# A change to a kernel

A Trainium2 kernel in Tile. Each change is traced through the code before it is run; then its result is given, and at the end why.

## The inputs

From the reference program:

~~~python
kernel_name = 'mk_adj_preln_d4_adj_128_3893f7'
~~~

The reference program's inputs, by name, type and shape:

~~~text
x: float32 [2708, 128]
adj: float32 [2708, 2708]
L1_gnn_msg_w: float32 [128, 256]
L1_gnn_msg_b: float32 [128]
L1_gnn_upd_w: float32 [128, 256]
L1_gnn_upd_b: float32 [128]
L1_gnn_ln_w: float32 [128]
L1_gnn_ln_b: float32 [128]
L2_gnn_W_msg: float32 [128, 128]
L2_gnn_b_msg: float32 [128]
L2_gnn_W_ih: float32 [384, 128]
L2_gnn_W_hh: float32 [384, 128]
L2_gnn_b_ih: float32 [384]
L2_gnn_b_hh: float32 [384]
L3_gnn_ff0_w: float32 [2, 128, 128]
L3_gnn_ff1_w: float32 [2, 128, 128]
L3_gnn_attn_w: float32 [2, 256]
L3_gnn_g1: float32 [128]
L3_gnn_b1: float32 [128]
L3_gnn_g2: float32 [128]
L3_gnn_b2: float32 [128]
~~~

## The kernel

This version passes the check below. Parts that the changes do not touch are left out, as marked.

~~~python
from contextlib import ExitStack
import concourse.bass as bass
import concourse.tile as tile
from concourse import mybir
from concourse._compat import with_exitstack
from concourse.masks import make_identity
F32 = mybir.dt.float32
BF16 = mybir.dt.bfloat16
AF = mybir.ActivationFunctionType
ALU = mybir.AluOpType
AX = mybir.AxisListType
U16 = mybir.dt.uint16
# ... lines 13 to 15 left out
P = 128
N = 2708
D = 128
NT = (N + P - 1) // P
FULL = N // P
TAIL = N - FULL * P
CH = 512
# ... lines 23 to 31 left out
GROUPS = [(t, min(4, NT - t)) for t in range(0, NT, 4)]
LIMIT = 30.0
def size(t):
    return min(P, N - t * P)
# ... lines 36 to 38 left out
def listed_layers(ctx: ExitStack, tc: tile.TileContext, x, adj, w, out, flag):
    nc = tc.nc
    const = ctx.enter_context(tc.tile_pool(name="const", bufs=1))
    small = ctx.enter_context(tc.tile_pool(name="small", bufs=3))
# ... lines 43 to 45 left out
    def bank(name):
        return ps.tile([P, CH], F32, tag="ps", name=name)
    xs = const.tile([P, NT, D], F32, name="xs")
    h = const.tile([P, NT, D], F32, name="hs")
    adjT = dram.tile([P, NT, N], F32, name="adjT")
    nc.vector.memset(xs[:, NT - 1, :], 0.0)
    nc.sync.dma_start(xs[:, 0:4, :], x[0 : 4 * P, :].rearrange("(t p) d -> p t d", p=P))
    def load_rest():
        for t, k in ((4, 8), (12, FULL - 12)):
            nc.sync.dma_start(xs[:, t : t + k, :], x[t * P : (t + k) * P, :].rearrange("(t p) d -> p t d", p=P))
        nc.sync.dma_start(xs[0:TAIL, FULL, :], x[FULL * P : N, :])
    ident = const.tile([P, P], F32, name="ident")
    make_identity(nc, ident)
    waiting = []
    def load(pool, name):
        t = pool.tile(list(w[name].shape), F32, name=name)
        waiting.append((t, w[name], {}))
        return t
    def load_columns(pool, name):
        k = w[name].shape[0] // P
        t = pool.tile([P, k], F32, name=name)
        waiting.append((t, w[name].rearrange("(k p) -> p k", p=P), dict(allow_slow_non_contiguous=True)))
# ... lines 68 to 74 left out
    def moments(src, name, pool=small):
        k = len(src)
        st = pool.tile([P, k, 6], F32, name=name + "_st")
        mv = pool.tile([P, k, 2], F32, name=name + "_mv")
        r = pool.tile([P, 4, k], F32, name=name + "_r")
        for q in range(k):
            nc.vector.bn_stats(st[:, q, :], src[q])
            nc.vector.bn_aggr(mv[:, q, :], st[:, q, :])
        nc.vector.tensor_scalar(r[:, 3, :], mv[:, :, 1], EPS, None, ALU.add)
        nc.gpsimd.tensor_tensor(r[:, 0, :], r[:, 3, :], minus_half[:, 0:k], ALU.pow)
        return mv, r
    def factors(mv, r):
        rstd, shift, tmp, ve = (r[:, q, :] for q in range(4))
        nc.vector.tensor_tensor(tmp, rstd, rstd, ALU.mult)
        nc.vector.tensor_tensor(tmp, tmp, ve, ALU.mult)
        nc.vector.tensor_scalar(tmp, tmp, -0.5, 1.5, ALU.mult, ALU.add)
        nc.vector.tensor_tensor(rstd, rstd, tmp, ALU.mult)
        nc.vector.scalar_tensor_tensor(shift, mv[:, :, 0], -1.0, rstd, op0=ALU.mult, op1=ALU.mult)
        return rstd, shift
    def scale_rows(dst, src, rstd, shift, func):
        for q in range(len(src)):
            nc.scalar.activation(dst[q], src[q], func, bias=shift[:, q : q + 1], scale=rstd[:, q : q + 1])
    def tiles_of(v, t, k):
        return [v[:, t + q, :] for q in range(k)]
    def span(t, k):
        return t * P, min(k * P, N - t * P)
    def turn(dst, p, rows, k, first=0, copy=None):
        for q in range(k):
            m = size(first + q)
            nc.tensor.transpose(p[:, q * P : q * P + m], rows(q)[0:m, :], ident[0:m, 0:m])
        n = span(first, k)[1]
        (copy or nc.vector.tensor_copy)(dst, p[:, 0:n])
    late = ctx.enter_context(tc.tile_pool(name="late", bufs=1))
    lists = ExitStack()
    keep = lists.enter_context(tc.tile_pool(name="keep", bufs=1))
# ... lines 110 to 121 left out
    nc.gpsimd.iota(count, [[1, P]], base=0, channel_multiplier=0, allow_small_or_imprecise_dtypes=True)
# ... lines 123 to 125 left out
    nc.gpsimd.tensor_copy(ident_h, ident)
    part = keep.tile([P, 1], F32, name="part")
    nc.gpsimd.iota(part, [[0, 1]], base=0, channel_multiplier=1, allow_small_or_imprecise_dtypes=True)
    before = keep.tile([P, P], BF16, name="before")
# ... lines 130 to 162 left out
    def turn_rows(g):
        t, k = GROUPS[g]
        c, n = span(t, k)
        turn(hT[:, c : c + n], bank("p_h1"), lambda q: h[:, t + q, :], k, t, nc.scalar.copy)
    def blocks_of(g):
        return 4 * g, min(4, NB - 4 * g)
    def destinations(g):
        b0, bn = blocks_of(g)
        p = bank("p_d")
# ... lines 172 to 183 left out
    def take_lead(g, rest=None):
        state["r", g] = []
        for src, dst, q0, q1, k in state.pop(("d", g)):
            r = (d_rest if rest is None else rest)[0:k, q0:q1, :]
            nc.vector.tensor_tensor(r, src, dst[0], ALU.subtract)
            state["r", g].append((r, dst))
# ... lines 190 to 193 left out
    def sum_rows(g):
        t, k = GROUPS[g]
        for q in range(t, t + k):
            junk = pool.tile([P, D], F32, name="junk")
            nc.scalar.activation(junk, xs[:, q, :], AF.Copy, accum_out=flat[:, 0, q : q + 1])
# ... lines 199 to 202 left out
    def sum_squares(g):
        t, k = GROUPS[g]
        for q in range(t, t + k):
            junk = pool.tile([P, D], F32, name="junk")
            nc.scalar.activation(
                junk, xs[:, q, :], AF.Square, bias=flat[:, 0, q : q + 1], accum_out=flat[:, 1, q : q + 1]
# ... lines 209 to 219 left out
    def normal_rows(dst, g, rstd=None, shift=None):
        t, k = GROUPS[g]
        for q in range(k):
            r, b = (flat[:, 2, t : t + k], flat[:, 0, t : t + k]) if rstd is None else (rstd, shift)
            scale_rows([dst[:, t + q, 0:D]], [xs[:, t + q, :]], r[:, q : q + 1], b[:, q : q + 1], AF.Relu)
# ... lines 225 to 233 left out
    marked = l0.enter_context(tc.tile_pool(name="l0n", bufs=8))
    turned = l0.enter_context(tc.tile_pool(name="l0t", bufs=5))
# ... lines 236 to 240 left out
    last_sums = lastp.tile([D, P + TAIL], F32, name="sums5")
# ... lines 242 to 271 left out
    def list_cut(c, s, n):
# ... lines 273 to 275 left out
        for b in range(4 * c, min(4 * c + 4, NB)):
            if b == n:
                units.append((b, nears.pop(n)[0:m, 0:m]))
# ... lines 279 to 289 left out
    def work_cut(c, s, between=()):
        steps = iter(between)
        g0, gk = GROUPS[s]
        t0, tk = GROUPS[c]
# ... lines 294 to 296 left out
        if s == 0:
            accs[c] = sump.tile([P, CH], F32, name="sums")
        dgs = []
        if c == s:
            for q in range(gk):
                m = size(g0 + q)
                e = (g0 + q) * P - lo
                dgs.append(marked.tile([P, P], F32, name="dg", bufs=4))
                nc.gpsimd.tensor_tensor(dgs[q][0:m, 0:m], a[0:m, q, e : e + m], ident[0:m, 0:m], ALU.mult)
        def products(n):
            m, w = size(n), span(t0, tk)[1]
            nc.tensor.matmul(
                accs[c][:, 0:w], h0[0:m, n, :], a[0:m, n - g0, t0 * P - lo : t0 * P - lo + w],
# ... lines 310 to 312 left out
        js = list(range(t0, t0 + tk))
        held = []
        turns = [js[q : q + 2] for q in range(0, tk, 2)] if gk < 4 == tk else [[j] for j in js]
        for js in turns:
            p = turnp.tile([P, CH], F32, name="p_T")
            k, n = size(js[0]), len(js)
            for i, j in enumerate(js):
                for q in range(gk):
                    m, e = size(g0 + q), j * P - lo
                    nc.tensor.transpose(
                        p[0:k, i * iw + q * P : i * iw + q * P + m], a[0:m, q, e : e + k], ident[0:m, 0:m]
                    )
            if not held:
                aT = turned.tile([P, 2 * CH], F32, name="aT")
            for i, j in enumerate(js):
# ... lines 328 to 333 left out
            if k < P or size(js[-1] + 1) < P or (len(held) + n) * iw > 2 * CH or js[-1] == t0 + tk - 1:
                j, n = held[0], len(held)
                written.append((
# ... lines 337 to 339 left out
            for _ in range(2 if c == 0 else 1):
# ... lines 341 to 343 left out
        for _ in steps:
# ... lines 345 to 347 left out
        for q, dg in enumerate(dgs):
# ... lines 349 to 362 left out
    def turn_sums(g):
        t, k = GROUPS[g]
        p = sums_p[g] = bank("p_s0")
        for q in range(k):
            m = size(t + q)
            nc.tensor.transpose(p[0:m, q * P : (q + 1) * P], sums_T[g][:, q * P : q * P + m], ident)
    def sums_of(g, q):
        return sums_p[g][:, q * P : (q + 1) * P]
    def spread(g):
        t, k = GROUPS[g]
        part_x = pool.tile([P, 4, D], F32, bufs=1, name="part_x")
        for q in range(k):
            nc.scalar.activation(part_x[:, q, :], sums_of(g, q), AF.Identity, scale=inv[:, t + q : t + q + 1])
            if q == k - 1:
                nc.gpsimd.tensor_tensor(xs[:, t : t + k, :], xs[:, t : t + k, :], part_x[:, 0:k, :], ALU.add)
            yield
    def add(g):
        t, k = GROUPS[g]
        invert(g)
        for q in range(k):
            m = size(t + q)
            nc.vector.scalar_tensor_tensor(
                xs[0:m, t + q, :], sums_of(g, q)[0:m, :], inv[0:m, t + q : t + q + 1], xs[0:m, t + q, :],
                op0=ALU.mult, op1=ALU.add,
            )
    def measure(g):
        state["m", g] = moments(tiles_of(xs, *GROUPS[g]), "n4")
    def rows(g):
        t, k = GROUPS[g]
        scale_rows(tiles_of(h, t, k), tiles_of(xs, t, k), *factors(*state.pop(("m", g))), AF.Relu)
# ... lines 393 to 397 left out
    nc.vector.tensor_scalar(offdiag, ident, -1.0, 1.0, ALU.mult, ALU.add)
    state["m", -1] = moments(tiles_of(xs, 0, 4), "n4")
# ... lines 400 to 486 left out
    def select_rows(t):
        sel = (selpool if t % 4 else opener).tile([P, NB, E], BF16, name="sel")
        compare(sel, ends4, ALU.is_ge)
        state[t] = dict(sel=sel, ys=[])
# ... lines 491 to 499 left out
    def fetch(t, half):
# ... lines 501 to 503 left out
            st["line"] = own_tile(t, [P, HP], F32, "line")
        if t == 0:
            y = bank("y0")[:, 0 : HB * C].rearrange("p (b c) -> p b c", c=C)
# ... lines 507 to 516 left out
        st["ys"].append(y)
    def place(t):
        st = state[t]
        lead = st["lead"]
        slot = own_tile(t, [P, NB], F32, "slot")
# ... lines 522 to 530 left out
        for half, y in enumerate(st.pop("ys")):
# ... lines 532 to 566 left out
    def project(k):
        p = projected[k] = bank("p_s") if k else sump.tile([P, CH], F32, name="sums")
# ... lines 569 to 590 left out
    for i, (c, s) in enumerate(order):
        g0, gk = GROUPS[s]
        list_cut(c, s, g0)
        if i == 0:
            state["f", 0] = factors(*state.pop(("m", -1)))
            list_cut(c, s, g0 + 1)
            state["m", 1] = moments(tiles_of(xs, *GROUPS[1]), "n4")
            list_cut(c, s, g0 + 2)
            state["f", 1] = factors(*state.pop(("m", 1)))
# ... lines 600 to 637 left out
        if c == LAST - 1:
            if s == 1:
                ranked = rank(0, FIRST, bank("p_r"))
# ... lines 641 to 654 left out
            if s == LAST - 1:
# ... lines 656 to 658 left out
                for _ in lift(LAST):
# ... lines 660 to 676 left out
    for _ in lift(LAST - 1):
# ... lines 678 to 683 left out
    waiting.append((upd_wT, w["upd_wT"], {}))
    for v, name in ((upd_b, "upd_b"), (ln_w, "ln_w"), (ln_b, "ln_b")):
        waiting.append((v, w[name].partition_broadcast(P), {}))
    W_msgT, W_ihT, W_hhT = load(late, "W_msgT"), load(late, "W_ihT"), load(late, "W_hhT")
    b_msg, b_ih, b_hh = load_columns(late, "b_msg"), load_columns(late, "b_ih"), load_columns(late, "b_hh")
    ff0T, ff0, ff1T = load(late, "ff0T"), load(late, "ff0"), load(late, "ff1T")
    attn = load_columns(late, "attn")
    gain1, shift1, gain2, shift2 = (load_columns(late, v) for v in ("g1", "b1", "g2", "b2"))
# ... lines 692 to 695 left out
    def late_weights():
# ... lines 697 to 700 left out
        for k in range(2):
            p = bank("p_w")[:, 0:2]
# ... lines 703 to 705 left out
    with (
        tc.tile_pool(name="l1i", bufs=2, reuse_waits="tile") as work,
        tc.tile_pool(name="l1w", bufs=1, reuse_waits="tile") as once,
        tc.tile_pool(name="l1s", bufs=3, reuse_waits="tile") as selpool,
        tc.tile_pool(name="l1b", bufs=3, reuse_waits="tile") as three,
        tc.tile_pool(name="l1y", bufs=2, space=PSUM, reuse_waits="tile") as ypool,
        tc.tile_pool(name="l1m", bufs=2, space=PSUM, reuse_waits="tile") as mpool,
        tc.tile_pool(name="l1p", bufs=1, space=PSUM, reuse_waits="tile") as acc,
        tc.tile_pool(name="l1r", bufs=1, space=PSUM, reuse_waits="tile") as rpool,
    ):
        def count_rows(t):
            some = work.tile([P, NB, S], BF16, name="some")
# ... lines 718 to 720 left out
        def load_late(t):
# ... lines 722 to 728 left out
            for i, (n, b) in enumerate(units):
                state["late", t].append((n, b, cols[0 : size(n), i, 0 : width(b)]))
            i = 0
            while i < len(units):
                n, b = units[i]
                k = 1
                while i + k < len(units) and units[i + k] == (n, b + k) and width(b + k) == JB:
# ... lines 736 to 749 left out
        def list_late(t, first, last):
            units = state.get(("late", t), [])[first:last]
# ... lines 752 to 757 left out
        def load_wide():
            cols = work.tile([P, AT_ONCE * JB + N - LAST * CH], F32, name="cols_a")
            cols = state["wide"] = cols[:, 0 : AT_ONCE * JB].rearrange("p (b e) -> p b e", e=JB)
            for i, (b, k) in enumerate(pieces):
                nc.sync.dma_start(
                    cols[i * TAIL : (i + 1) * TAIL, 0:k, :],
                    adj[FULL * P : N, b * JB : (b + k) * JB].rearrange("r (b e) -> r b e", e=JB),
                )
        def list_wide():
# ... lines 767 to 769 left out
            rows_of = [TAIL * sum(k > q for b, k in pieces) for q in range(WIDE)]
            for q, m in enumerate(rows_of):
                nc.vector.max(tops[0:m, q, :], cols[0:m, q, :])
            for q, m in enumerate(rows_of):
                nc.vector.max_index(tops_at[0:m, q, :], tops[0:m, q, :], cols[0:m, q, :])
            state["tops"] = tops, tops_at
        def place_wide():
            tops, tops_at = state.pop("tops")
            for i, (b, k) in enumerate(pieces):
                for dst, src in ((val, tops), (col, tops_at)):
                    nc.sync.dma_start(
                        dst[0:TAIL, NT - 1, b : b + k, :], src[i * TAIL : (i + 1) * TAIL, 0:k, :]
# ... lines 782 to 785 left out
        def put_values(t):
            st = state[t]
            for q, n in enumerate((HP, NB - HP)):
# ... lines 789 to 794 left out
        def put_more(t, k):
            st = state[t]
            for b in range(HP + (NB - HP) * (k - 1) // (GB - 1), HP + (NB - HP) * k // (GB - 1)):
                nc.scalar.activation(
                    st["put", 1][:, b - HP, :], st["mine"][:, b - HP, :], AF.Identity, scale=st["value"][:, b : b + 1]
# ... lines 800 to 815 left out
        def sources_rest(k):
# ... lines 817 to 820 left out
            for q in range(2):
                t = 2 * k + q
                nc.scalar.activation(gs[:, q, :], gs[:, q, :], AF.Identity, scale=own[:, t : t + 1])
# ... lines 824 to 856 left out
        def close_tile(t):
# ... lines 858 to 861 left out
            nc.tensor.matmul(aggs[g][:, t % 4, 0:m], gs[0:m, t % 2, :], ident[0:m, 0:m], start=False, stop=True)
            first, k = GROUPS[g]
            if t == first + k - 1:
# ... lines 865 to 873 left out
        def mix(g):
            t, k = GROUPS[g]
            p = mixed[g] = bank("p_u")
# ... lines 877 to 882 left out
        def update(g, step):
            t, k = GROUPS[g]
            if step == 0:
# ... lines 886 to 894 left out
                if whole < k:
                    nc.vector.tensor_tensor(u[0:TAIL, whole, :], pv[0:TAIL, whole, :], upd_b[0:TAIL, :], ALU.add)
                ups[g] = [u]
            u = ups[g][0]
            rows = tiles_of(u, 0, k)
            if step == 1:
                nc.scalar.activation(u[:, 0:k, :], u[:, 0:k, :], AF.Gelu)
            if step == 2:
                nc.vector.tensor_tensor(u[:, 0:k, :], u[:, 0:k, :], h[:, t : t + k, :], ALU.add)
                ups[g].append(moments(rows, "n1u"))
            if step in (3, 6):
                ups[g].append(factors(*ups[g].pop()))
            if step == 4:
                scale_rows(rows, rows, *ups[g].pop(), AF.Identity)
                for v, op in ((ln_w, ALU.mult), (ln_b, ALU.add)):
                    nc.gpsimd.tensor_tensor(u[:, 0:k, :], u[:, 0:k, :], v.unsqueeze(1).to_broadcast([P, k, D]), op)
            if step == 5:
                nc.vector.tensor_tensor(xs[:, t : t + k, :], xs[:, t : t + k, :], u[:, 0:k, :], ALU.add)
                ups[g].append(moments(tiles_of(xs, t, k), "n2"))
            if step == 7:
                scale_rows(tiles_of(h, t, k), tiles_of(xs, t, k), *ups[g].pop(), AF.Relu)
# ... lines 916 to 918 left out
        for g, (first, n) in enumerate(GROUPS[:-1]):
            at = (first + n + 1) * GB
# ... lines 921 to 925 left out
            for step, when in enumerate(steps):
                updates.setdefault(divmod(when, GB), []).append((g, step))
# ... lines 928 to 936 left out
        def period(t, opening):
            now, c, b, a = (0 <= t + q < NT for q in range(4))
            last = 0 <= t - 1 < NT
# ... lines 940 to 942 left out
            for k in range(GB):
                run(*opening.get(k, ()))
# ... lines 945 to 952 left out
                if k == 1 and last:
# ... lines 954 to 958 left out
                if k == 1 and last:
# ... lines 960 to 1023 left out
        def run(*steps):
# ... lines 1025 to 1028 left out
        run(
# ... lines 1030 to 1045 left out
    l3 = ctx.enter_context(tc.tile_pool(name="l3", bufs=1, side="right", reuse_waits="tile"))
    h3 = l3.tile([P, NT, D], F32, name="h3")
# ... lines 1048 to 1058 left out
    RUNS = ((0, 3), (3, 8), (11, 8), (19, 3))
    MOST = 8
    accs = ctx.enter_context(tc.tile_pool(name="l23p", bufs=1, space=PSUM, reuse_waits="tile"))
    clock = [0.0]
    following = []
    def follow(steps):
        following.append([steps, clock[0]])
    def spend(units):
        clock[0] += units
    def advance():
        for f in list(following):
            while f[1] <= clock[0]:
                wait = next(f[0], None)
                if wait is None:
                    following.remove(f)
                    break
                f[1] = clock[0] + wait
    ready = set()
    padded = []
    def weigh(run, unit, pool):
        c, n = span(*run)
        j, k = divmod(unit, 2)
        wt = pool.tile([P, n], F32, name="wt") if n == run[1] * P else padded[unit % len(padded)]
# ... lines 1082 to 1086 left out
    def products(run, numbers, pool, ahead, before=None):
        banks = None
# ... lines 1089 to 1091 left out
        for u in range(units + ahead):
            if u < units:
                while u // 2 not in ready:
                    spend(0.5)
                    advance()
                wts.append(weigh(run, u, pool))
# ... lines 1098 to 1100 left out
            if v == 0:
                if before:
                    before()
                banks = banks_of(run, numbers)
            r0, rn = run
            j, k = divmod(v, 2)
            wt = wts[v]
            for q in range(rn):
                s = k * rn + q
                nc.tensor.matmul(
                    banks[s // 3][:, s % 3, :], wt[:, q * P : (q + 1) * P], hv[:, j, k, :],
# ... lines 1112 to 1114 left out
            spend(0.29 * rn)
            advance()
        return banks
    def banks_of(run, numbers):
        return [
            accs.tile([P, CH], F32, tag=f"acc{b}", name="att")[:, 0 : 3 * (D + 1)].rearrange("p (s d) -> p s d", s=3)
            for b in numbers[0 : (2 * run[1] + 2) // 3]
        ]
    def in_place(run, banks):
        r0, rn = run
        sums = [banks[s // 3][:, s % 3, :] for s in range(2 * rn)]
        inv3 = out_pool.tile([P, 2 * MOST], F32, name="inv3")
        for k in range(2):
            for q0, q1 in ((0, rn - 1), (rn - 1, rn)):
                m, s = size(r0 + q1 - 1), k * rn
                if q1 > q0:
                    nc.vector.reciprocal(
                        inv3[0:m, s + q0 : s + q1], banks[s // 3][0:m, (s + q0) % 3 : (s + q1 - 1) % 3 + 1, D]
                    )
        return sums, inv3, False
    def evacuate(run, banks):
        r0, rn = run
        res = out_pool.tile([P, 2 * MOST, D + 1], F32, bufs=1, name="res")
        inv3 = out_pool.tile([P, 2 * MOST], F32, name="inv3")
        tails = (rn - 1, 2 * rn - 1) if size(r0 + rn - 1) < P else ()
        for s in tails:
            nc.gpsimd.memset(res[:, s, :], 1.0)
        s = 0
        while s < 2 * rn:
            k = min(3 - s % 3, 2 * rn - s)
            m = P
            if s in tails:
                k, m = 1, TAIL
            elif s + k - 1 in tails:
                k -= 1
            copy = nc.vector.tensor_copy if s // 3 % 3 == 2 else nc.scalar.copy
            copy(res[0:m, s : s + k, :], banks[s // 3][0:m, s % 3 : s % 3 + k, :])
            s += k
        nc.vector.reciprocal(inv3[:, 0 : 2 * rn], res[:, 0 : 2 * rn, D])
        return [res[:, s, :] for s in range(2 * rn)], inv3, True
    def close(run, sums, first):
        res, inv3, whole = sums
        k0 = min(2, run[1] - first)
        t0 = run[0] + first
        n = 2 * k0
        att = out_pool.tile([P, 4, D], F32, name="att_s")
        for s in range(n):
            i = s % 2 * run[1] + first + s // 2
            m = P if whole else size(t0 + s // 2)
            if m < P:
                nc.gpsimd.memset(att[:, s, :], 0.0)
            nc.vector.scalar_tensor_tensor(
                att[0:m, s, :], res[i][0:m, 0:D], inv3[0:m, i : i + 1], h3[0:m, t0 + s // 2, :],
                op0=ALU.mult, op1=ALU.add,
            )
        rows = tiles_of(att, 0, n)
        mv = moments(rows, "n4")
        yield 4.5
        scale_rows(rows, rows, *factors(*mv), AF.Identity)
        yield 4
        p = bank("p_aT")
        for s in range(n):
            nc.tensor.transpose(p[:, s * P : (s + 1) * P], att[:, s, :], ident)
        spend(0.25 * n)
        zT = out_pool.tile([P, 4, P], F32, name="z4T")
        nc.scalar.activation(
            zT[:, 0:n, :], p.rearrange("p (s i) -> p s i", s=4)[:, 0:n, :], AF.Identity, bias=shift2, scale=gain2
        )
        yield 1.5
        p = bank("p_o")
        for s in range(n):
            nc.tensor.matmul(
                p[:, s * D : (s + 1) * D], zT[:, s, :], ff1T[:, s % 2 * D : (s % 2 + 1) * D], start=True, stop=True
            )
        spend(0.33 * n)
        v = p.rearrange("p (q k d) -> p q k d", q=2, k=2)[:, 0:k0, :, :]
        el = out_pool.tile([P, 2, 2, D], F32, name="el")[:, 0:k0, :, :]
        po = out_pool.tile([P, 2, 2, D], F32, name="po")[:, 0:k0, :, :]
        nc.scalar.activation(el, v, AF.Relu, scale=-1.0)
        nc.scalar.activation(po, v, AF.Relu, scale=0.5)
        nc.scalar.activation(el, el, AF.Exp, scale=-1.0)
        less = out_pool.tile([P, 2, D], F32, name="less")
        nc.gpsimd.tensor_scalar(less[:, 0:k0, :], xs[:, t0 : t0 + k0, :], -1.0, None, ALU.add)
        nc.gpsimd.tensor_tensor(po[:, :, 0, :], po[:, :, 0, :], po[:, :, 1, :], ALU.add)
        nc.gpsimd.tensor_tensor(less[:, 0:k0, :], less[:, 0:k0, :], po[:, :, 0, :], ALU.add)
        yield 6
        y = out_pool.tile([P, 2, D], F32, name="y")
        nc.vector.tensor_tensor(el[:, :, 0, :], el[:, :, 0, :], el[:, :, 1, :], ALU.add)
        nc.vector.scalar_tensor_tensor(
            y[:, 0:k0, :], el[:, :, 0, :], 0.5, less[:, 0:k0, :], op0=ALU.mult, op1=ALU.add
        )
# ... lines 1206 to 1211 stand in the diff
        def fetch_half(i):
            n, q = divmod(i, 2)
            m = size(n)
            nc.sync.dma_start(seen[0:m, q, :], adj[n * P : n * P + m, q * half : (q + 1) * half])
        for i in range(2):
            fetch_half(i)
        for i in range(2 * NT):
            yield 4.2
            v = seen[0 : size(i // 2), i % 2, :]
            nc.scalar.activation(v, v, AF.Relu, scale=-1.0, accum_out=below[0 : size(i // 2), i : i + 1])
            if i + 2 < 2 * NT:
                fetch_half(i + 2)
        yield 4
        nc.vector.tensor_scalar(below, below, 0.0, None, ALU.is_gt)
        nc.vector.reduce_sum(below[:, 2 * NT : 2 * NT + 1], below[:, 0 : 2 * NT], AX.X)
        nc.vector.tensor_tensor(flag, flag, below[:, 2 * NT : 2 * NT + 1], ALU.add)
    def close_run(run, sums, apart=9):
        for first in range(0, run[1], 2):
            follow(close(run, sums, first))
            yield apart
    with (
        tc.tile_pool(name="l2a", bufs=3, reuse_waits="tile") as apool,
        tc.tile_pool(name="l2g", bufs=1, reuse_waits="tile") as pool,
        tc.tile_pool(name="l2z", bufs=2, reuse_waits="tile") as zpool,
        tc.tile_pool(name="l3v", bufs=4, reuse_waits="tile") as vpool,
    ):
        def aggregate(t0, k0, pa, j0):
            c, n = span(t0, k0)
            jn = min(PIECE, NT - j0)
            a = apool.tile([P, PIECE, CH], F32, name="a2")
            whole = jn - 1 if j0 + jn == NT else jn
            nc.sync.dma_start(a[:, 0:whole, 0:n], adjT[:, j0 : j0 + whole, c : c + n])
            if whole < jn:
                nc.sync.dma_start(a[0:TAIL, whole, 0:n], adjT[0:TAIL, NT - 1, c : c + n])
            most = min(whole, PIECE - 1)
            nc.vector.tensor_scalar(mask[:, j0 : j0 + most, c : c + n], a[:, 0:most, 0:n], 0.0, None, ALU.is_gt)
            if most < jn:
                m = size(j0 + most)
                nc.gpsimd.tensor_scalar(
                    mask[0:m, j0 + most, c : c + n], a[0:m, most, 0:n], 0.0, None, ALU.is_gt
                )
            for j in range(j0, j0 + jn):
                k = size(j)
                nc.tensor.matmul(
                    pa[:, 0:n], h[0:k, j, :], a[0:k, j - j0, 0:n], start=(j == 0), stop=(j == NT - 1)
                )
                spend(n / CH)
                advance()
        def finish_chunk(t0, k0, pa):
            c, n = span(t0, k0)
            u = n / CH
            aggc = pool.tile([D, CH], F32, tag="t2", name="aggc")
            nc.scalar.copy(aggc[:, 0:n], pa[:, 0:n])
            hc = zpool.tile([D, CH], F32, name="hc")
            turn(hc[:, 0:n], bank("p_h2"), lambda q: h[:, t0 + q, :], k0, t0, nc.scalar.copy)
            spend(u)
            for t in range(t0, t0 + k0):
# ... lines 1269 to 1272 left out
            p = bank("p_m")
            nc.tensor.matmul(p[:, 0:n], W_msgT, aggc[:, 0:n], start=True, stop=True)
            msg = pool.tile([D, CH], F32, name="msg")
            nc.scalar.activation(msg[:, 0:n], p[:, 0:n], AF.Relu, bias=b_msg[:, 0:1])
# ... lines 1277 to 1281 left out
            nc.scalar.activation(half_n[:, 0:n], ph[:, 0:n], AF.Identity, bias=half_b, scale=0.5)
# ... lines 1283 to 1285 left out
            for k in range(2):
                nc.tensor.matmul(prz[k][:, 0:n], W_ihT[:, k * D : (k + 1) * D], msg[:, 0:n], start=False, stop=True)
                nc.scalar.activation(gate[:, k, 0:n], prz[k][:, 0:n], AF.Tanh, bias=gate_b[:, k : k + 1], scale=0.5)
            nc.tensor.matmul(pi[:, 0:n], W_ihT[:, 2 * D : 3 * D], msg[:, 0:n], start=True, stop=True)
            spend(7 * u)
# ... lines 1291 to 1295 left out
            nc.scalar.activation(nn[:, 0:n], nn[:, 0:n], AF.Tanh, bias=b_ih[:, 2:3])
# ... lines 1297 to 1302 left out
            p = bank("p_y")
            whole = k0 if size(t0 + k0 - 1) == P else k0 - 1
            for q in range(k0):
                m = size(t0 + q)
                nc.tensor.transpose(p[0:m, q * D : (q + 1) * D], y[:, q * P : q * P + m], ident)
            spend(u)
            for q0, q1, m in ((0, whole, P), (whole, k0, TAIL)):
                if q1 > q0:
                    xv = xs[0:m, t0 + q0 : t0 + q1, :]
                    pv = p[0:m, q0 * D : q1 * D].rearrange("p (q d) -> p q d", d=D)
                    nc.vector.tensor_tensor(xv, xv, pv, ALU.add)
            x_rows, h_rows = tiles_of(xs, t0, k0), tiles_of(h3, t0, k0)
            mv = moments(x_rows, "n3")
            yield 6
            scale_rows(h_rows, x_rows, *factors(*mv), AF.Relu)
            yield 2
            mv = moments(h_rows, "n3z")
            yield 4
            z = zpool.tile([P, 4, D], F32, name="z3")
            scale_rows(tiles_of(z, 0, k0), h_rows, *factors(*mv), AF.Identity)
            yield 4
            zT = zpool.tile([D, CH], F32, name="z3T")
            turn(
                zT[:, 0:n], bank("p_z"), lambda q: z[:, q, :], k0, t0,
                lambda dst, src: nc.scalar.activation(dst, src, AF.Identity, bias=shift1, scale=gain1),
            )
            spend(u)
            yield 2
            for q in range(k0):
                t = t0 + q
                m = size(t)
                p = bank("p_hv")
                nc.tensor.matmul(p[0:m, 0:NX], zT[:, q * P : q * P + m], w_x, start=True, stop=True)
                spend(0.6)
                nc.scalar.activation(hv[0:m, t, :, D], p[0:m, 2 * D : 2 * D + 2], AF.Exp, scale=0.01)
                nc.scalar.activation(lift[0:m, t, :], p[0:m, 2 * D : 2 * D + 2], AF.Exp, scale=0.99)
# ... lines 1339 to 1346 left out
            nc.scalar.activation(
                own_e[:, 0 : 2 * k0].rearrange("p (k t) -> p k t", k=2),
                score[:, t0 : t0 + k0, 2:4].rearrange("p t k -> p k t"), AF.Exp, scale=-0.99,
            )
            yield 2
            p = bank("p_row")
            nc.tensor.transpose(p[0 : 2 * k0, 0:P], own_e[:, 0 : 2 * k0], ident)
            turned = pool.tile([8, P], F32, name="own_T")
            nc.scalar.copy(turned[0 : 2 * k0, :], p[0 : 2 * k0, 0:P])
            passed = wdram.tile([8, P], F32, name="own_d")
            nc.scalar.dma_start(passed[0 : 2 * k0, :], turned[0 : 2 * k0, :])
            yield 6
            for k in range(2):
                nc.scalar.dma_start(
                    row[:, k, c : c + n],
                    passed[k * k0 : (k + 1) * k0, :].rearrange("t i -> (t i)")[0:n].partition_broadcast(P),
                )
        for g, (t0, k0) in enumerate(GROUPS):
            pa = accs.tile([P, CH], F32, tag=f"acc{g % 2}", name="p_agg")
            if g == 0:
                update(LAST, 0)
                update(LAST, 1)
                update(LAST - 1, 6)
                update(LAST - 1, 7)
            for i, j0 in enumerate(range(0, NT, PIECE)):
                aggregate(t0, k0, pa, j0)
                if g > 0:
                    continue
                for step in ((2,), (3, 4), (5,), (6, 7), ())[i]:
                    update(LAST, step)
                if i == 2:
                    nc.gpsimd.memset(mask[:, NT - 1, :], 0)
            if g == 0:
                blank_rows()
                nc.vector.tensor_copy(ident_8, ident)
                late_weights()
            follow(finish_chunk(t0, k0, pa))
            advance()
        last = RUNS[0]
        banks = products(last, (0, 1), vpool, 2)
    ordered.close()
    out_pool = ctx.enter_context(tc.tile_pool(name="l3o", bufs=2))
    wide = out_pool.tile([P, 2, NT * 4], F32, name="wide")
    sv = score.rearrange("p t c -> p (t c)")
    nc.vector.tensor_scalar(wide[:, 0, :], sv, LIMIT, None, ALU.is_gt)
    nc.vector.tensor_scalar(wide[:, 1, :], sv, -LIMIT, None, ALU.is_lt)
    over = out_pool.tile([P, 1], F32, name="over3")
    nc.vector.reduce_sum(over, wide, AX.XY)
    nc.vector.tensor_tensor(flag, flag, over, ALU.add)
    for q in range(5):
        padded.append(out_pool.tile([P, RUNS[-1][1] * P], F32, tag=f"padded{q}", bufs=1, name=f"padded{q}"))
        nc.gpsimd.memset(padded[q], 0.0)
    with tc.tile_pool(name="l3w", bufs=5) as wpool, tc.manual_schedule():
        follow(look_through())
        for run, numbers in zip(RUNS[1:], ((2, 3, 4, 5, 0, 1), (2, 3, 4, 5, 0, 1), (2, 3))):
            def work_off(last=last, banks=banks):
# ... lines 1403 to 1412 stand in the diff
    const = ctx.enter_context(tc.tile_pool(name="const", bufs=1))
    small = ctx.enter_context(tc.tile_pool(name="small", bufs=4))
    ps = ctx.enter_context(tc.tile_pool(name="ps", bufs=2, space=PSUM))
    def bank(name):
        return ps.tile([P, CH], F32, tag="ps", name=name)
    xs = const.tile([P, NT, D], F32, name="xs")
    hs = const.tile([P, NT, D + 1], F32, name="hs")
    h = hs[:, :, 0:D]
    nc.vector.memset(xs[:, NT - 1, :], 0.0)
    nc.vector.memset(hs[:, :, D : D + 1], 1.0)
    nc.sync.dma_start(xs[:, 0:FULL, :], x[0 : FULL * P, :].rearrange("(t p) d -> p t d", p=P))
    nc.sync.dma_start(xs[0:TAIL, FULL, :], x[FULL * P : N, :])
    ident = const.tile([P, P], F32, name="ident")
    make_identity(nc, ident)
    offdiag = const.tile([P, P], F32, name="offdiag")
    nc.vector.tensor_scalar(offdiag, ident, -1.0, 1.0, ALU.mult, ALU.add)
    ones = const.tile([P, P], BF16, name="ones")
    nc.vector.memset(ones, 1.0)
    def load_matrix(name):
        t = const.tile(list(w[name].shape), F32, name=name)
        nc.scalar.dma_start(t, w[name])
        return t
    def load_columns(name):
        k = w[name].shape[0] // P
        t = const.tile([P, k], F32, name=name)
        nc.scalar.dma_start(t, w[name].rearrange("(k p) -> p k", p=P), allow_slow_non_contiguous=True)
        return t
    def load_rows(name):
        t = const.tile([P, w[name].shape[0]], F32, name=name)
        nc.scalar.dma_start(t, w[name].partition_broadcast(P))
        return t
    msg_wT, upd_wT = load_matrix("msg_wT"), load_matrix("upd_wT")
    W_msgT, W_ihT, W_hhT = load_matrix("W_msgT"), load_matrix("W_ihT"), load_matrix("W_hhT")
    ff0T, ff1T = load_matrix("ff0T"), load_matrix("ff1T")
    msg_b, b_msg = load_columns("msg_b"), load_columns("b_msg")
    b_ih, b_hh = load_columns("b_ih"), load_columns("b_hh")
    attn = load_columns("attn")
    upd_b, ln_w, ln_b = load_rows("upd_b"), load_rows("ln_w"), load_rows("ln_b")
    g1, b1, g2, b2 = load_rows("g1"), load_rows("b1"), load_rows("g2"), load_rows("b2")
    def over_groups(v, groups):
        return v.unsqueeze(1).to_broadcast([P, groups, D])
    def layer_norm(dst, src, groups, relu=False, gain=None, shift=None):
        with tc.tile_pool(name="ln", bufs=1) as pool:
            xc = pool.tile([P, groups, D], F32, name="ln_xc")
            sq = pool.tile([P, groups, D], F32, name="ln_sq")
            st = pool.tile([P, 4, groups], F32, name="ln_st")
            mean, var, rstd, tmp = (st[:, k, :] for k in range(4))
            nc.vector.reduce_sum(mean, src, AX.X)
            nc.vector.tensor_scalar(mean, mean, -1.0 / D, None, ALU.mult)
            nc.vector.tensor_tensor(xc, src, mean.unsqueeze(2).to_broadcast([P, groups, D]), ALU.add)
            nc.vector.tensor_tensor(sq, xc, xc, ALU.mult)
            nc.vector.reduce_sum(var, sq, AX.X)
            nc.vector.tensor_scalar(var, var, 1.0 / D, EPS, ALU.mult, ALU.add)
            nc.scalar.activation(tmp, var, AF.Sqrt)
            nc.vector.reciprocal(rstd, tmp)
            nc.vector.tensor_tensor(tmp, rstd, rstd, ALU.mult)
# ... lines 1469 to 1471 left out
            scale = rstd.unsqueeze(2).to_broadcast([P, groups, D])
            if relu:
                nc.vector.scalar_tensor_tensor(dst, xc, 0.0, scale, op0=ALU.max, op1=ALU.mult)
            elif gain is None:
                nc.vector.tensor_tensor(dst, xc, scale, ALU.mult)
            else:
                nc.vector.tensor_tensor(xc, xc, scale, ALU.mult)
                nc.vector.tensor_tensor(xc, xc, over_groups(gain, groups), ALU.mult)
                nc.vector.tensor_tensor(dst, xc, over_groups(shift, groups), ALU.add)
    def rows_to_T(dst, rows):
        for t0 in range(0, NT, 4):
            p = bank("p_rT")
            ts_ = range(t0, min(t0 + 4, NT))
            for k, t in enumerate(ts_):
                nc.tensor.transpose(p[:, k * P : k * P + size(t)], rows[0 : size(t), t, :], ident[0 : size(t), 0 : size(t)])
            c = min(4 * P, N - t0 * P)
            nc.vector.tensor_copy(dst[:, t0 * P : t0 * P + c], p[:, 0:c])
    def block_T(dst, src, n, evacuate):
        for t0 in range(0, NT, 4):
            p = bank("p_bT")
            ts_ = list(range(t0, min(t0 + 4, NT)))
            for k, t in enumerate(ts_):
                nc.tensor.transpose(p[0 : size(t), k * P : k * P + n], src[0:n, t * P : t * P + size(t)], ident[0:n, 0:n])
            pv = p.rearrange("p (k n) -> p k n", n=P)
            whole = sum(size(t) == P for t in ts_)
            evacuate(dst[:, t0 : t0 + whole, 0:n], pv[:, 0:whole, 0:n])
            if whole < len(ts_):
                evacuate(dst[0:TAIL, FULL, 0:n], pv[0:TAIL, whole, 0:n])
    layer_norm(h, xs, NT, relu=True)
    with tc.tile_pool(name="l0", bufs=3) as pool, tc.tile_pool(name="l0p", bufs=6, space=PSUM) as acc:
        G = 3
        for e0 in range(0, NT, G):
# ... lines 1504 to 1511 left out
            nc.sync.dma_start(a[0:TAIL, FULL, 0:cw], adj[FULL * P : N, c0 : c0 + cw])
            accs = [acc.tile([P, D + 1], F32, tag="acc", name="acc0") for _ in es]
            for n in range(NT):
                for k, e in enumerate(es):
# ... lines 1516 to 1522 left out
            for k, e in enumerate(es):
# ... lines 1524 to 1530 left out
                nc.vector.scalar_tensor_tensor(
                    xs[0:m, e, :], accs[k][0:m, 0:D], inv, xs[0:m, e, :], op0=ALU.mult, op1=ALU.add
                )
    layer_norm(h, xs, NT, relu=True)
    with tc.tile_pool(name="l1", bufs=1) as keep:
# ... lines 1536 to 1540 left out
        for c, n in CHUNKS:
            p = bank("p_s")
            nc.tensor.matmul(p[:, 0:n], msg_wT[:, 0, :], hT[:, c : c + n], start=True, stop=True)
            nc.scalar.activation(sT[:, c : c + n], p[:, 0:n], AF.Identity, bias=msg_b[:, 0:1])
            p = bank("p_d")
            nc.tensor.matmul(p[:, 0:n], msg_wT[:, 1, :], hT[:, c : c + n], start=True, stop=True)
            nc.vector.tensor_copy(dT[:, c : c + n], p[:, 0:n])
        with (
            tc.tile_pool(name="l1a", bufs=1) as apool,
            tc.tile_pool(name="l1s", bufs=2) as spool,
            tc.tile_pool(name="l1r", bufs=3) as rpool,
            tc.tile_pool(name="l1g", bufs=3) as gpool,
            tc.tile_pool(name="l1p", bufs=2, space=PSUM) as bpool,
        ):
            for t in range(NT):
# ... lines 1556 to 1558 left out
                parts = spool.tile([P, 3, N], BF16, name="parts")
                for k in range(3):
                    nc.gpsimd.tensor_copy(parts[0:m, k, :], a[0:m, :])
                    if k < 2:
                        nc.gpsimd.tensor_tensor(a[0:m, :], a[0:m, :], parts[0:m, k, :], ALU.subtract)
                for r0 in range(0, m, 4):
                    rows = rpool.tile([P, N], BF16, name="rows")
                    for q in range(4):
                        nc.sync.dma_start(rows[32 * q : 32 * q + 3, :], parts[r0 + q : r0 + q + 1, :, :])
                    for q in range(4):
                        i = t * P + r0 + q
                        g = gpool.tile([P, N], F32, name="g")
                        nc.scalar.activation(g, dT, AF.Gelu, bias=sT[:, i : i + 1])
# ... lines 1572 to 1590 left out
        for t in range(NT):
            m, c = size(t), t * P
            p = bank("p_u")
# ... lines 1594 to 1599 left out
        nc.vector.tensor_tensor(xs, xs, u, ALU.add)
    layer_norm(h, xs, NT, relu=True)
    with tc.tile_pool(name="l2", bufs=1) as keep:
# ... lines 1603 to 1605 left out
        bias = keep.tile([P, 2], F32, name="bias2")
        nc.vector.tensor_tensor(bias, b_ih[:, 0:2], b_hh[:, 0:2], ALU.add)
        with (
            tc.tile_pool(name="l2a", bufs=3) as apool,
            tc.tile_pool(name="l2t", bufs=2) as tpool,
            tc.tile_pool(name="l2p", bufs=2, space=PSUM) as acc,
# ... lines 1612 to 1623 left out
        with tc.tile_pool(name="l2g", bufs=2) as pool, tc.tile_pool(name="l2q", bufs=1, space=PSUM) as gates:
            for c, n in CHUNKS:
                hc = hT[:, c : c + n]
                p = bank("p_m")
                nc.tensor.matmul(p[:, 0:n], W_msgT, aggT[:, c : c + n], start=True, stop=True)
                msg = pool.tile([P, CH], F32, name="msg")
                nc.scalar.activation(msg[:, 0:n], p[:, 0:n], AF.Relu, bias=b_msg[:, 0:1])
                rz = []
                for k in range(2):
# ... lines 1633 to 1636 left out
                    nc.scalar.activation(gate[:, 0:n], p[:, 0:n], AF.Sigmoid, bias=bias[:, k : k + 1])
                    rz.append(gate)
# ... lines 1639 to 1648 left out
                nc.scalar.activation(nn[:, 0:n], nn[:, 0:n], AF.Tanh, bias=b_ih[:, 2:3])
# ... lines 1650 to 1653 left out
                for k in range((n + P - 1) // P):
                    t = c // P + k
                    m = size(t)
                    p = bank("p_y")
                    nc.tensor.transpose(p[0:m, 0:D], y[:, k * P : k * P + m], ident)
                    nc.vector.tensor_tensor(xs[0:m, t, :], xs[0:m, t, :], p[0:m, 0:D], ALU.add)
    layer_norm(h, xs, NT, relu=True)
    with tc.tile_pool(name="l3", bufs=1) as keep:
# ... lines 1662 to 1664 left out
        att = keep.tile([P, NT, 2, D], F32, name="att")
        nc.vector.memset(att[:, NT - 1, :, :], 0.0)
        with tc.tile_pool(name="l3n", bufs=1) as pre:
# ... lines 1668 to 1671 left out
            for t in range(NT):
                m = size(t)
                p = bank("p_hh")
                nc.tensor.matmul(p[0:m, 0 : 2 * D], xnT[:, t * P : t * P + m], ff0T, start=True, stop=True)
                nc.vector.tensor_copy(hh[0:m, t, :, :], p[0:m, 0 : 2 * D].rearrange("p (h d) -> p h d", h=2))
            for k in range(2):
                hhT = pre.tile([D, N], F32, name="hhT")
                for c, n in CHUNKS:
                    p = bank("p_hT")
# ... lines 1681 to 1686 left out
                for c, n in CHUNKS:
                    p = bank("p_sd")
                    nc.tensor.matmul(p[:, 0:n], spread, hhT[:, c : c + n], start=True, stop=True)
                    nc.vector.tensor_copy(dst[:, k, c : c + n], p[:, 0:n])
                for t in range(NT):
                    m = size(t)
                    p = bank("p_ss")
# ... lines 1694 to 1697 left out
        with (
            tc.tile_pool(name="l3a", bufs=2) as apool,
            tc.tile_pool(name="l3e", bufs=3) as epool,
            tc.tile_pool(name="l3t", bufs=2) as tpool,
            tc.tile_pool(name="l3p", bufs=2, space=PSUM) as acc,
        ):
            for t in range(NT):
# ... lines 1705 to 1710 left out
                for k in range(2):
# ... lines 1712 to 1721 left out
                    nc.scalar.activation(ev, ev, AF.Identity, bias=s)
                    nc.vector.scalar_tensor_tensor(ev, ev, 0.01, ev, op0=ALU.mult, op1=ALU.max)
                    nc.scalar.activation(ev, ev, AF.Exp, bias=low, accum_out=total)
# ... lines 1725 to 1733 left out
                    nc.vector.scalar_tensor_tensor(
                        att[0:m, t, k, :], p[0:m, :], inv, h[0:m, t, :], op0=ALU.mult, op1=ALU.add
                    )
        av = att.rearrange("p t k d -> p (t k) d")
        layer_norm(av, av, 2 * NT, gain=g2, shift=b2)
        with tc.tile_pool(name="l3o", bufs=3) as pool:
            for t in range(NT):
                m = size(t)
                p = bank("p_aT")
                for k in range(2):
                    nc.tensor.transpose(p[:, k * P : k * P + m], att[0:m, t, k, :], ident[0:m, 0:m])
# ... lines 1745 to 1747 left out
                p = bank("p_o")
                for k in range(2):
                    nc.tensor.matmul(
                        p[0:m, k * D : (k + 1) * D], aT[:, k * P : k * P + m], ff1T[:, k * D : (k + 1) * D],
# ... lines 1752 to 1754 left out
                el = pool.tile([P, 2 * D], F32, name="el")
                po = pool.tile([P, 2 * D], F32, name="po")
                nc.vector.tensor_scalar(el[0:m, :], v, 0.0, None, ALU.min)
                nc.vector.tensor_scalar(po[0:m, :], v, 0.0, None, ALU.max)
                nc.scalar.activation(el[0:m, :], el[0:m, :], AF.Exp)
                nc.vector.scalar_tensor_tensor(el[0:m, :], el[0:m, :], -1.0, po[0:m, :], op0=ALU.add, op1=ALU.add)
                nc.vector.tensor_tensor(el[0:m, 0:D], el[0:m, 0:D], el[0:m, D : 2 * D], ALU.add)
                nc.vector.scalar_tensor_tensor(
                    xs[0:m, t, :], el[0:m, 0:D], 0.5, xs[0:m, t, :], op0=ALU.mult, op1=ALU.add
                )
                nc.sync.dma_start(out[t * P : t * P + m, :], xs[0:m, t, :])
def kernel(**inputs):
# ... lines 1767 to 1774 left out
    laid_out = {
# ... lines 1776 to 1791 left out
        "ff1T": heads_T(inputs["L3_gnn_ff1_w"]),
# ... lines 1793 to 1805 left out
    with tile.TileContext(nc) as tc:
        with tc.tile_pool(name="flag", bufs=1) as pool:
# ... lines 1808 to 1810 left out
            with tc.tile_pool(name="flagp", bufs=1, space=PSUM) as one:
# ... lines 1812 to 1821 left out
~~~

## The check

Each version is built for the chip and then run in the instruction-level simulator with its race detector on. The run must end, and the outputs must be finite and agree with the reference within bounds. A version can fail by a data race, a semaphore race, a deadlock, NaN or inf, wrong values, a read of memory that it has not written, or a refusal by the build. The simulator fills memory that was never written with NaN and refuses most reads of bytes that still belong to an earlier tile. Tile gives a tile its slot at its first write; tiles of one tag take their slots in the order in which the code first writes them, while other ready work may be reordered; a deadlock over slots is found when the kernel is built.

## Change 1, to the kernel above

~~~diff
--- before.py
+++ after.py
@@ -1206,6 +1206,72 @@
         for q in range(k0):
             m, i = size(t0 + q), (t0 + q) * P
             nc.sync.dma_start(out[i : i + m, :], y[0:m, q, :])
+    def close_last(run, sums):
+        res, inv3, _ = sums
+        t0, rn = run
+        parts = [(first, k0, out_pool.tile([P, 4, D], F32, name="att_s")) for first, k0 in ((0, 2), (2, 1))]
+        nc.gpsimd.memset(parts[1][2][:, 0:2, :], 0.0)
+        def less_of(first, k0):
+            v = out_pool.tile([P, 2, D], F32, name="less")[:, 0:k0, :]
+            nc.gpsimd.tensor_scalar(v, xs[:, t0 + first : t0 + first + k0, :], -1.0, None, ALU.add)
+            return v
+        less = [less_of(0, 2)]
+        mvs = []
+        for first, k0, att in parts:
+            for s in range(2 * k0):
+                i = s % 2 * rn + first + s // 2
+                m = size(t0 + first + s // 2)
+                nc.vector.scalar_tensor_tensor(
+                    att[0:m, s, :], res[i][0:m, 0:D], inv3[0:m, i : i + 1], h3[0:m, t0 + first + s // 2, :],
+                    op0=ALU.mult, op1=ALU.add,
+                )
+            mvs.append(moments(tiles_of(att, 0, 2 * k0), "n4"))
+        (fa, fb), (ra, rb) = (factors(*mv) for mv in mvs), (tiles_of(att, 0, 2 * k0) for _, k0, att in parts)
+        scale_rows(ra, ra, *fa, AF.Identity)
+        for q, row_b in enumerate(rb):
+            nc.vector.tensor_scalar(row_b, row_b, fb[0][:, q : q + 1], fb[1][:, q : q + 1], ALU.mult, ALU.add)
+        while following:
+            spend(1)
+            advance()
+        less.append(less_of(2, 1))
+        turned = []
+        for first, k0, att in parts:
+            p = bank("p_aT")
+            n = 2 * k0
+            for s in range(n):
+                nc.tensor.transpose(p[:, s * P : (s + 1) * P], att[:, s, :], ident)
+            zT = out_pool.tile([P, 4, P], F32, name="z4T")
+            nc.scalar.activation(
+                zT[:, 0:n, :], p.rearrange("p (s i) -> p s i", s=4)[:, 0:n, :], AF.Identity, bias=shift2, scale=gain2
+            )
+            turned.append(zT)
+        heads = []
+        for (first, k0, att), zT in zip(parts, turned):
+            p = bank("p_o")
+            for s in range(2 * k0):
+                nc.tensor.matmul(
+                    p[:, s * D : (s + 1) * D], zT[:, s, :], ff1T[:, s % 2 * D : (s % 2 + 1) * D], start=True, stop=True
+                )
+            v = p.rearrange("p (q k d) -> p q k d", q=2, k=2)[:, 0:k0, :, :]
+            el = out_pool.tile([P, 2, 2, D], F32, name="el")[:, 0:k0, :, :]
+            po = out_pool.tile([P, 2, 2, D], F32, name="po")[:, 0:k0, :, :]
+            nc.vector.tensor_scalar(el, v, 0.0, None, ALU.min)
+            nc.scalar.activation(po, v, AF.Relu, scale=0.5)
+            nc.scalar.activation(el, el, AF.Exp)
+            heads.append((el, po))
+        ys = [out_pool.tile([P, 2, D], F32, name="y")[:, 0:k0, :] for _, k0, _ in parts]
+        (el, po), (el_b, po_b) = heads
+        base, base_b = less
+        nc.gpsimd.tensor_tensor(po[:, :, 0, :], po[:, :, 0, :], po[:, :, 1, :], ALU.add)
+        nc.gpsimd.tensor_tensor(base, base, po[:, :, 0, :], ALU.add)
+        nc.vector.tensor_tensor(el[:, :, 0, :], el[:, :, 0, :], el[:, :, 1, :], ALU.add)
+        nc.vector.tensor_tensor(po_b[:, :, 0, :], po_b[:, :, 0, :], po_b[:, :, 1, :], ALU.add)
+        nc.vector.tensor_tensor(base_b, base_b, po_b[:, :, 0, :], ALU.add)
+        nc.vector.scalar_tensor_tensor(ys[0], el[:, :, 0, :], 0.5, base, op0=ALU.mult, op1=ALU.add)
+        nc.sync.dma_start(out[t0 * P : (t0 + 2) * P, :].rearrange("(t p) d -> p t d", p=P), ys[0])
+        nc.vector.tensor_tensor(el_b[:, :, 0, :], el_b[:, :, 0, :], el_b[:, :, 1, :], ALU.add)
+        nc.vector.scalar_tensor_tensor(ys[1], el_b[:, :, 0, :], 0.5, base_b, op0=ALU.mult, op1=ALU.add)
+        nc.sync.dma_start(out[(t0 + 2) * P : N, :], ys[1][0:TAIL, 0, :])
     def look_through():
         half = N // 2
         seen = h.rearrange("p t d -> p (t d)")[:, 0:N].rearrange("p (q e) -> p q e", q=2)
@@ -1403,10 +1469,7 @@
                 follow(close_run(last, evacuate(last, banks)))
             banks = products(run, numbers, wpool, 3, work_off)
             last = run
-        follow(close_run(last, in_place(last, banks), 2))
-        while following:
-            spend(1)
-            advance()
+        close_last(last, in_place(last, banks))
 @with_exitstack
 def dense_layers(ctx: ExitStack, tc: tile.TileContext, x, adj, w, out):
     nc = tc.nc
~~~

### Trace

1. The hunks.
- Hunk 1 adds `close_last(run, sums)`. It allocates from `out_pool` (bufs=2) the tags `att_s` ×2, `less` ×2, `z4T` ×2, `el` ×2, `po` ×2 and `y` ×2. From `small` (bufs=3) it takes `n4_st/_mv/_r` ×2, and from `ps` it takes `p_aT` ×2 and `p_o` ×2. It ends with two output DMAs.
- Hunk 2 replaces `follow(close_run(last, in_place(...), 2))` and the drain with one `close_last` call. The drain moves inside the function, after the scaling of the rows.

2. Shapes. N=2708, so FULL=21, TAIL=20, NT=22. The last run is `(19, 3)`: t0=19, rn=3. Part A is tiles 19 and 20 (k0=2, four slices); part B is tile 21 (k0=1, two slices, 20 live rows). `i = s % 2 * rn + first + s // 2` gives 0,3,1,4 for A and 2,5 for B, which are head 0 and head 1 of each tile as in `close`. `in_place` fills `inv3` columns 0,1,3,4 on 128 rows and columns 2,5 on 20 rows. The reads use m=128 for A and m=20 for B, so each read lies on written bytes.

3. Are rows 20..127 of part B defined before the transposes? `nc.gpsimd.memset(parts[1][2][:, 0:2, :], 0.0)` covers both slices, and the vector write then replaces rows 0..19. For zero rows the variance is 0, `r[:,3]` is EPS, the power is finite, and the shift is -0·rstd. The rows stay 0 after `tensor_scalar(..., mult, add)`. The transposes of `att[:, s, :]` read only finite values.

4. Slots of `att_s`: two are taken before the drain. Would a generator still in `following` need an `att_s`, or hold one until a transpose later in the code? Under `manual_schedule` that would be a cycle if the vector queue stopped ahead of that generator's own `factors`. The clock has to be run by hand.
- `work_off` enters `close_run((11,8), evacuate)` at v=0 with spacing 9; call that clock 0. `products` spends 0.29·3=0.87 per unit, and `j, k = divmod(v, 2)` over 22 tiles gives 44 units.
- First trips: at 0.87 `close(0)` is queued, at 1.74 it starts, at 6.96 it reaches `factors`, at 11.31 its transposes (spend 1.0), at 14.05 its matmuls (spend 1.32, wait until 21.37).
- Middle: `close(2)` is queued at 10.44 and starts at 12.31. `close(4)` is queued at 19.72, starts at 20.59, transposes at 29.87, reaches its matmuls at 32.61, and waits until 39.93.
- Last: `close(6)` is queued at 29.00 and starts at 30.87, so its `factors` follow at 35.67 (advance 33). Advance 38 (40.02) ends `close(4)` and runs the transposes of `close(6)`; advance 40 (42.76) runs its matmuls, and it waits until 50.08. `close_run` itself ends at advance 36.
- After unit 44 the clock is 47.56. Only `close(6)` is left of the closes, past its transposes and waiting for its `y` stage.

So both `att_s` slots have all their readers earlier in the code, and the drain opens no new one. This suspicion is closed with about six advances in hand.

5. Could `look_through` still be pending? It yields 44 times 4.2 and then 4. With steps of 2.32 that is about 90 advances, against 88 in the two 8-tile runs plus 44 in this one and the added spends. It ends before the drain, and if it did not, it takes none of the tags in question.

6. `less`: when `close_last` begins, `close(4)` has ended and `close(6)` holds one slot. `less_of(0, 2)` takes the free one. The drain executes the last read of the `close(6)` tile (`y = el*0.5 + less`), and only then does `less_of(2, 1)` come. Its slot is that of `close(6)`, whether slots rotate or come from a free list. Calling both before the drain would have stalled; the code does not.

7. `el`, `po`, `z4T`, `y`: `close(6)` holds one `el` until the drain, and the new ones come after it. Two live tiles fit two slots. `y` of `close(6)` is written in the drain; `ys[0]` and `ys[1]` are first written later and wait only for earlier output DMAs. `small` has three slots; `close(6)` finished with its `n4` tiles at advance 33, so two new sets fit.

8. PSUM: each `p_aT` is read by the activation right after its transposes, and each `p_o` by `tensor_scalar` and `activation` before the next is written. Even a single `ps` slot would proceed. Vector reads `v` (min) while scalar reads the same bank (Relu): is that a bank conflict? The Trainium skill says that read against read of one bank also collides. Both are accesses to one tile, and Tile's bank tracker serializes two engines on a bank within a tensor. `bufs` of `ps` is in a line left out.

9. Arithmetic: `close` had exp(-relu(-v)); now exp(min(v,0)), the same value. `po` is relu(0.5v), `base` is xs-1+po0+po1, and the result is 0.5(e0+e1)+base. The formula matches for both parts. Part B reads columns 0:256 of its `p_o`, all 128 rows of which are written by matmuls from full `z4T` slices.

10. Operands: `tensor_scalar(row_b, ...)` takes two fp32 `[P,1]` pointer scalars, which is legal. The min has one PSUM input and an SBUF fp32 output. GpSimd touches only SBUF. `(fa, fb), (ra, rb) = (generator), (generator)` unpacks two items from each. `factors` returns (rstd, shift), in the order `scale_rows` expects.

11. Output: `out[2432:2688]` as `p t d` is [128,2,128], equal to `ys[0]`. `out[2688:2708]` is 20 rows, equal to `ys[1][0:20, 0, :]`. Every row is stored once. No tag grows in size.

12. Weighing: the riskiest new access is the early first write of two `att_s` tiles before the drain. The clock count closes it: `close(6)` passes its transposes at advance 38 of 44. Next comes `less`, closed by `less.append(less_of(2, 1))` standing after the drain. No fault was found, so the version is expected to pass.

Verdict before the run: it passes the check (chance of passing: 87 in 100).

### Result

The version passed the check. It also gave the right result on a Trainium2 chip.

## Why change 1 passed

A near version deadlocked:

~~~text
DeadlockException: Deadlock detected!
Tile less_12394 (needed by I-12397, InstTensorScalarPtr from kernel.py::1216) is waiting for a slot of tag 'less' (without tag= or offset=, a tile's tag is its name) of pool 'l3o' (bufs=2); all of that tag's slots are held by less_12369, less_12393.
If the tiles on a line above must be live at the same time, raise bufs= for their tag or give some of them another tag.
  line 1866, in kernel: with tile.TileContext(nc) as tc:
~~~

From that version to this one:

~~~diff
--- before.py
+++ after.py
@@ -1211,8 +1211,10 @@
         t0, rn = run
         parts = [(first, k0, out_pool.tile([P, 4, D], F32, name="att_s")) for first, k0 in ((0, 2), (2, 1))]
-        less = [out_pool.tile([P, 2, D], F32, name="less")[:, 0:k0, :] for _, k0, _ in parts]
         nc.gpsimd.memset(parts[1][2][:, 0:2, :], 0.0)
-        for (first, k0, _), v in zip(parts, less):
+        def less_of(first, k0):
+            v = out_pool.tile([P, 2, D], F32, name="less")[:, 0:k0, :]
             nc.gpsimd.tensor_scalar(v, xs[:, t0 + first : t0 + first + k0, :], -1.0, None, ALU.add)
+            return v
+        less = [less_of(0, 2)]
         mvs = []
         for first, k0, att in parts:
@@ -1232,4 +1234,5 @@
             spend(1)
             advance()
+        less.append(less_of(2, 1))
         turned = []
         for first, k0, att in parts:
~~~

The easiest break was the `less` tag, which has two slots in `l3o` (bufs=2). When `close_last` starts, the `close` generator for first=6 of run `(11, 8)` has written its `less` but has not read it in `y`; that read is issued only in `while following: spend(1); advance()`.

The near version wrote both new `less` tiles before that loop. The message shows it: `less_12369` and `less_12393` hold the slots, and `less_12394`, needed by a TensorScalarPtr, waits. By the clock, `less_12369` is likely the generator's tile; its reader stands later in the code and, under `manual_schedule`, behind vector work (`factors`) that waits for the stopped GpSimd queue, so the wait can never end.

The passing version writes only `less = [less_of(0, 2)]` before the loop and calls `less.append(less_of(2, 1))` after it, when the generator's last read has been issued. The message states the deciding rule: a tile waits while all slots of its tag are held.

The two early `att_s` tiles fit because first=6 issues its transposes at advance 38 of 44. The new `el`, `po` and `z4T` tiles come after the loop.

The trace in hindsight. The forecast was right. Step 6 decided it: it placed one live `less` with the first=6 generator, and its "Calling both before the drain would have stalled" is what the near version's message shows. Step 4's clock recounts exactly: transposes at 40.02, matmuls at 42.76, 47.56 after 44 units, leaving only that generator in its `y` stage. 

The 44 units rest partly on left-out lines of `products`; step 8 noted that `bufs` of `ps` is left out. The pass settles for the build that `att_s`, `el`, `po` and `ps` found slots in this order; the correct chip result supports the arithmetic of step 9 and the row coverage of step 11.

To carry over. When a tail is inlined ahead of a drain of pending generators under manual scheduling, count for each shared tag the tiles those generators still hold, and place any first write beyond the free slots after the drain that issues their last reads.
